# A change to a kernel

A Trainium2 kernel in raw Bass. Each change is traced through the code before it is run; then its result is given, and at the end why.

## The inputs

From the reference program:

~~~python
kernel_name = 'mk_conv_attn_hybrid_d2_conv_nhwc128_r4_824e5c'
~~~

The reference program's inputs, by name, type and shape:

~~~text
x: float32 [16, 16, 16, 32]
L0_conv_w_qkv: float32 [32, 384]
L0_conv_w_out: float32 [128, 32]
L0_conv_b_out: float32 [32]
L0_conv_g_ln: float32 [32]
L0_conv_b_ln: float32 [32]
L1_attn_Wq: float32 [32, 32]
L1_attn_Wk: float32 [32, 32]
L1_attn_Wv: float32 [32, 32]
L1_ffn_W: float32 [32, 32]
L1_ffn_V: float32 [32, 32]
L1_ffn_gamma: float32 [32]
L1_ffn_beta: float32 [32]
~~~

## The kernel

This version passes the check below. Parts that the changes do not touch are left out, as marked.

~~~python
from contextlib import ExitStack
import numpy as np
import concourse.bass as bass
from concourse import mybir
ALU = mybir.AluOpType
ACT = mybir.ActivationFunctionType
F32 = mybir.dt.float32
BF16 = mybir.dt.bfloat16
I32 = mybir.dt.int32
AX_X = mybir.AxisListType.X
P = 128
def conv_attn_rnn(nc, x, w_qkv, w_out, b_out, g_ln, b_ln, w_q, w_k, w_v, w_ffn, v_ffn, gamma, beta, out):
    B, HH, WW, C = x.shape
    T = HH * WW
    G = P // C
    R = B // G
    HALVES = T // P
    HEADS = w_out.shape[0] // C
    TW = HALVES * P
    RC = G * HALVES * C
    ATTN_SCALE = float(C) ** -0.5
# ... lines 22 to 34 stand in the diff
            return ctx.enter_context(nc.sbuf_tensor(name, shape, dt))
        def sem(name):
            return ctx.enter_context(nc.semaphore(name))
        bank = [ctx.enter_context(nc.psum_tensor(f"bank{i}", [P, 512], F32)) for i in range(8)]
        x_tok = sb("x_tok", [P, R, HALVES, G, C])
        wqkv4 = sb("wqkv4", [P, 3 * P])
        wqk4_b = sb("wqk4_b", [P, 2 * P], BF16)
        wout_sb = sb("wout_sb", [P, C])
        wout_sum = sb("wout_sum", [P, 1])
        wout_c = sb("wout_c", [P, C])
        wout_bd = sb("wout_bd", [P, HEADS, C])
# ... lines 46 to 58 left out
        vT_bd = sb("vT_bd", [P, P])
        score_bd = sb("score_bd", [P, P])
        ident = sb("ident", [P, P])
        ident_b = sb("ident_b", [P, P], BF16)
        rep_id = sb("rep_id", [C, G, C])
        negid_b = sb("negid_b", [P, P], BF16)
# ... lines 65 to 77 left out
        xnT = sb("xnT", [P, R, TW])
        xnT_b = sb("xnT_b", [P, R, TW], BF16)
        xn1 = sb("xn1", [P, R, HALVES, G, C + 1])
        xb = sb("xb", [P, R, G * HALVES, C])
        qmax_b = sb("qmax_b", [P, R, HALVES, G, HEADS], BF16)
        kmax_b = sb("kmax_b", [P, R, G], BF16)
        qshift = sb("qshift", [P, R, P], BF16)
        kshift = sb("kshift", [P, R, P], BF16)
# ... lines 86 to 90 left out
        z4 = sb("z4", [P, R, G * HALVES, HEADS * C])
        z = sb("z", [P, R, G * HALVES, C])
        zg = sb("zg", [P, R, G * HALVES, C])
        sq = sb("sq", [P, 3, R, G * HALVES, C])
        ln_sum = sb("ln_sum", [P, 3, R, G * HALVES])
        ln_mean = sb("ln_mean", [P, 3, R, G * HALVES])
        ln_ve = sb("ln_ve", [P, 3, R, G * HALVES])
        ln_rs = sb("ln_rs", [P, 3, R, G * HALVES])
        t1 = sb("t1", [P, R, G * HALVES, C])
        tc = sb("tc", [P, 2, R, G * HALVES, C])
        tn = sb("tn", [P, 2, R, HALVES, G, C])
        tnT = sb("tnT", [P, R, TW])
# ... lines 103 to 112 stand in the diff
        tn2T = sb("tn2T", [P, R, TW])
        wxT = sb("wxT", [P, R, TW])
        bn_stats = sb("bn_stats", [P, R, 6])
        bn_mv = sb("bn_mv", [P, 2])
        bn_in = sb("bn_in", [P, 2])
        bn_tot = sb("bn_tot", [P, 2])
        bn_sc = sb("bn_sc", [P, 8])
        wxn = sb("wxn", [P, STRIDE, R, CHUNKS])
        ys = sb("ys", [P, R, CHUNKS, STRIDE])
        warm = sb("warm", [P, WARM, R, CHUNKS])
        out_tok = sb("out_tok", [P, R, HALVES, G, C])
        diff = sb("diff", [P, R, CHUNKS - 1])
        worst = sb("worst", [P, 2])
        again = sb("again", [1, 1], I32)
        state = sb("state", [P, R, STRIDE])
# ... lines 128 to 135 left out
        s_rows = sem("s_rows")
# ... lines 137 to 153 left out
        s_negA = sem("s_negA")
        s_shA = sem("s_shA")
        s_qk = sem("s_qk")
        s_expA = sem("s_expA")
        s_gram = sem("s_gram")
        s_gramS = sem("s_gramS")
# ... lines 160 to 162 left out
        s_z4 = sem("s_z4")
# ... lines 164 to 170 left out
        s_T = sem("s_T")
        s_tnT = sem("s_tnT")
        s_tnTb = sem("s_tnTb")
        s_u = sem("s_u")
        s_uT = sem("s_uT")
        s_uTb = sem("s_uTb")
        s_v1 = sem("s_v1")
        s_maxB = sem("s_maxB")
        s_redB = sem("s_redB")
        s_negB = sem("s_negB")
        s_shB = sem("s_shB")
# ... lines 182 to 187 stand in the diff
        s_wx = sem("s_wx")
        s_wxS = sem("s_wxS")
        s_bnin = sem("s_bnin")
        s_bnp = sem("s_bnp")
        s_bnve = sem("s_bnve")
# ... lines 193 to 200 stand in the diff
        s_worst = sem("s_worst")
        s_votes = sem("s_votes")
        s_flag = sem("s_flag")
        s_mm = sem("s_mm")
        s_state = sem("s_state")
        s_kept = sem("s_kept")
# ... lines 207 to 212 stand in the diff
        block = ctx.enter_context(nc.Block())
        @block.sync
        def _(sp):
            for r in range(R):
                for h in range(HALVES):
                    sp.dma_start(x_tok[:, r, h], batches(x, r, h)).then_inc(s_x[r], 16)
            sp.dma_start(wout_sb[:], w_out).then_inc(s_wout, 16)
            sp.dma_start(brow[C:C + 1, :], b_out.rearrange("(a c) -> a c", a=1)).then_inc(s_wout, 16)
            def store(time):
                for r in range(R):
                    sp.wait_ge(s_fin, time * R + r + 1)
# ... lines 224 to 231 left out
        def _(pool):
            count = [0]
            def link(ins):
                count[0] += 1
                ins.then_inc(s_pool, 1)
# ... lines 237 to 240 left out
            link(pool.memset(ident[:], 0.0))
            select(ident[:], ALU.not_equal, 1.0, 0, [[-1, P]]).then_inc(s_ident, 1)
# ... lines 243 to 251 left out
            def gn_cast(r):
                pool.wait_ge(s_xnT, r + 1)
                pool.tensor_copy(xnT_b[:, r], xnT[:, r]).then_inc(s_xnTb, 1)
# ... lines 255 to 281 left out
            def heads(r):
                pool.wait_ge(s_z4, G * (r + 1))
                link(pool.tensor_tensor(z4[:, r, :, 0:2 * C], z4[:, r, :, 0:2 * C], z4[:, r, :, 2 * C:4 * C], ALU.add))
                pool.tensor_tensor(z[:, r], z4[:, r, :, 0:C], z4[:, r, :, C:2 * C], ALU.add).then_inc(s_z, 1)
                pool.wait_ge(s_z, r + 1)
                pool.tensor_tensor(zg[:, r], z[:, r], gln_bc[:, None, :].broadcast_to([P, 8, C]),
                                   ALU.mult).then_inc(s_zg, 1)
# ... lines 289 to 291 left out
            def cast(src, dst, ready, done, r):
                pool.wait_ge(ready, r + 1)
                pool.tensor_copy(dst[:, r], src[:, r]).then_inc(done, 1)
            def casts(r):
                cast(tnT, tnT_b, s_tnT, s_tnTb, r)
                cast(uT, uT_b, s_uT, s_uTb, r)
            for r in range(2):
                heads(r)
                power(0, r)
                power(1, r)
            heads(2)
# ... lines 303 to 305 left out
            heads(3)
# ... lines 307 to 316 left out
            pool.memset(state[:, :, 0:STRIDE - 1], 0.0).then_inc(s_kept, 1)
            with step_by_step(pool):
                with pool.Fori(0, CHUNKS) as j:
                    pool.wait_ge(s_state, (j + 1) * STRIDE + 1)
                    pool.tensor_copy(ys[:, :, bass.ds(j, 1), :], state[:, :, None, :]).then_inc(s_kept, 1)
        @block.scalar
        def _(act):
# ... lines 324 to 326 left out
            for n, w in enumerate((gamma, beta)):
                at = 3 * P + 5 * C + n
                act.dma_start(w_raw[:, at:at + 1], w.rearrange("(c a) -> c a", a=1)).then_inc(s_wraw, 16)
            act.dma_start(gln_bc[:], g_ln.partition_broadcast(P)).then_inc(s_lnp, 16)
            act.dma_start(bln_bc[:], b_ln.partition_broadcast(P)).then_inc(s_lnp, 16)
            def evac(dst, src, ready, n, done):
                act.wait_ge(ready, n)
                act.copy(dst, src).then_inc(done, 1)
            evac(wqkv4[:], bank[0][:, 0:3 * P], s_rep, 1, s_wqkv4)
            evac(small4[:], bank[1][:, 0:5 * C + 2], s_rep, 2, s_small4)
            for r in range(R):
                evac(xn1[:, r, :, :, 0:C], bank[4 + r][:, 0:256].rearrange("p (h g c) -> p h g c", h=2, g=G),
                     s_xnk, r + 1, s_xn1)
            def exp_a(r):
                for g in range(G):
                    act.wait_ge(s_qk, r * G + g + 1)
                    act.activation(eqk[:, r, g], bank[g][:], ACT.Exp).then_inc(s_expA, 1)
            def square(n, src, r):
                act.wait_ge(s_sqin[n], r + 1)
                act.activation(sq[:, n, r], src[:, r], ACT.Square).then_inc(s_sq[n], 1)
            def square_z(r):
                act.wait_ge(s_z, r + 1)
                act.activation(sq[:, 0, r], z[:, r], ACT.Square).then_inc(s_sq[0], 1)
            def gram_out(r):
                evac(gram[:, r], bank[4][0:C + 1, :], s_gram, r + 1, s_gramS)
            def project(r):
                evac(tnT[:, r], bank[5][:, 0:TW], s_T, r + 1, s_tnT)
# ... lines 354 to 359 stand in the diff
                    act.activation(probsT[:, r, g], bank[g][:, 0:3 * P], ACT.Exp).then_inc(s_expB, 1)
            def finish(r):
                evac(tn2T[:, r], bank[4][:, 0:TW], s_T2, r + 1, s_tn2T)
                evac(wxT[:, r], bank[4][:, 0:TW], s_wx, r + 1, s_wxS)
            def square_1(r):
                square(1, tc[:, 0], r)
            def square_2(r):
                square(2, tc[:, 1], r)
            exp_a(0)
# ... lines 369 to 418 stand in the diff
            def link(ins):
                count[0] += 1
                ins.then_inc(s_dve, 1)
                dve.wait_ge(s_dve, count[0])
            dve.memset(qshift[:], 0.0)
            dve.memset(kshift[:], 0.0)
            dve.memset(sshift[:], 0.0)
            dve.memset(ones_f[:], 1.0)
            dve.memset(xn1[:, :, :, :, C:], 1.0)
            dve.memset(proj[:], 0.0).then_inc(s_rows, 1)
            dve.wait_ge(s_rows, 1)
            dve.wait_ge(s_ident, 1)
            dve.tensor_copy(ident_b[:], ident[:])
            link(dve.tensor_scalar(negid_b[:], ident[:], -1.0, None, ALU.mult))
            def gn_stats_of(r):
                dve.wait_ge(s_xT, r + 1)
                link(dve.bn_stats(gn_stats[:, r], bank[4 + r][:, 0:TW]))
                link(dve.bn_aggr(gn_mv[:, r], gn_stats[:, r]))
                dve.tensor_scalar(gn_ve[:, r:r + 1], gn_mv[:, r, 1:2], EPS, None, ALU.add).then_inc(s_gnve, 1)
            def gn_apply(r):
                dve.wait_ge(s_gnrs, r + 1)
                dve.tensor_scalar(xnT[:, r], bank[4 + r][:, 0:TW], gn_mv[:, r, 0:1], gn_rs[:, r:r + 1],
# ... lines 441 to 443 left out
            dve.tensor_copy(wqk4_b[:], wqkv4[:, 0:2 * P]).then_inc(s_wqkb, 1)
# ... lines 445 to 451 left out
            def weights():
# ... lines 453 to 465 left out
                dve.tensor_tensor(small_bd[:], small4[:, 0:5 * C].rearrange("p (n c) -> p n c", n=5)[:, :, None, :]
                                  .broadcast_to([P, 5, G, C]), blockmask[:, None].broadcast_to([P, 5, G, C]),
                                  ALU.mult).then_inc(s_wprep, 1)
                link(dve.tensor_reduce(bsum[C:C + 1, :], brow[C:C + 1, :], AX_X, ALU.add))
                link(dve.tensor_scalar(bsum[C:C + 1, :], bsum[C:C + 1, :], 1.0 / C, None, ALU.mult))
                link(dve.tensor_scalar(proj[C:C + 1, 0:C], brow[C:C + 1, :], bsum[C:C + 1, 0:1], None, ALU.subtract))
                link(dve.memset(proj[C:C + 1, P:P + 1], 1.0))
                dve.wait_ge(s_wpe, 2)
                dve.tensor_copy(proj[0:C, 0:P], bank[3][0:C, 0:P]).then_inc(s_wev, 1)
                dve.wait_ge(s_wpe, 3)
                dve.tensor_scalar(score_bd[:], bank[2][:, 0:P], ATTN_SCALE, None, ALU.mult)
# ... lines 477 to 483 stand in the diff
                    dve.wait_ge(s_maxA, r * G + g + 1)
                    dve.tensor_reduce(qmax_b[:, r, :, g, :],
                                      bank[g][:, 0:256].rearrange("p (h e d) -> p h e d", h=2, d=C), AX_X, ALU.max)
# ... lines 487 to 494 stand in the diff
                    dve.wait_ge(s_ctx, 2 * r + half + 1)
                    ins = dve.reciprocal(ksum_r[:, r, 2 * half:2 * half + 2], m[half][:, :, P])
                link(ins)
                for g in range(G):
                    ins = dve.scalar_tensor_tensor(
                        out=ctxo[:, r, g, 0:P], in0=m[g // 2][:, g % 2, 0:P], scalar=ksum_r[:, r, g:g + 1],
# ... lines 501 to 508 stand in the diff
                    link(dve.reciprocal(rq, o[:, :, P:P + HEADS]))
                    dve.tensor_tensor(z4[:, r].rearrange("p (h g) (e c) -> p g h e c", h=2, e=HEADS)[:, g],
                                      o[:, :, 0:P].rearrange("p h (e c) -> p h e c", e=HEADS),
                                      rq[:, :, :, None].broadcast_to([P, 2, HEADS, C]), ALU.mult).then_inc(s_z4, 1)
            def bc(t):
                return t[:, :, None].broadcast_to([P, G * HALVES, C])
            def variance(n, r):
                dve.wait_ge(s_sq[n], r + 1)
                link(dve.tensor_reduce(ln_sum[:, n, r], sq[:, n, r], AX_X, ALU.add))
                dve.tensor_scalar(ln_ve[:, n, r], ln_sum[:, n, r], 1.0 / C, EPS, ALU.mult, ALU.add).then_inc(s_ve[n], 1)
            def center(n, src, r):
                link(dve.tensor_reduce(ln_mean[:, n, r], src[:, r], AX_X, ALU.add))
                link(dve.tensor_scalar(ln_mean[:, n, r], ln_mean[:, n, r], 1.0 / C, None, ALU.mult))
                dve.tensor_tensor(tc[:, n - 1, r], src[:, r], bc(ln_mean[:, n, r]), ALU.subtract).then_inc(s_sqin[n], 1)
# ... lines 523 to 528 left out
                dve.wait_ge(s_zg, r + 1)
                link(dve.tensor_tensor(zg[:, r], zg[:, r], bc(ln_rs[:, 0, r]), ALU.mult))
                dve.wait_ge(s_xb, r + 1)
                link(dve.tensor_tensor(t1[:, r], zg[:, r], xb[:, r], ALU.add))
                center(1, t1, r)
            def max_b(r):
                for g in range(G):
                    dve.wait_ge(s_maxB, r * G + g + 1)
                    dve.tensor_reduce(smax_b[:, r, 0, g:g + 1], bank[g][:, 0:P], AX_X, ALU.max)
                    dve.tensor_reduce(smax_b[:, r, 1, g:g + 1], bank[g][:, P:3 * P], AX_X, ALU.max).then_inc(s_redB, 1)
            def shift_b(r):
# ... lines 540 to 547 stand in the diff
                link(dve.tensor_tensor(t2[:, r], attn[:, r], t1[:, r], ALU.add))
                center(2, t2, r)
            def wx_stats(r):
                dve.wait_ge(s_wxS, r + 1)
                link(dve.bn_stats(bn_stats[:, r], wxT[:, r]))
            weights()
            max_a(0)
# ... lines 555 to 575 stand in the diff
            normalize(1, 2)
            max_b(1)
            variance(0, 3)
            shift_b(1)
            gain(3)
# ... lines 581 to 592 stand in the diff
            wx_stats(R - 1)
            link(dve.bn_aggr(bn_mv[:], bn_stats[:].rearrange("p r n -> p (r n)")))
            link(dve.tensor_copy(bn_in[:, 0:1], bn_mv[:, 0:1]))
            dve.scalar_tensor_tensor(out=bn_in[:, 1:2], in0=bn_mv[:, 0:1], scalar=bn_mv[:, 0:1], in1=bn_mv[:, 1:2],
                                     op0=ALU.mult, op1=ALU.add).then_inc(s_bnin, 1)
            dve.wait_ge(s_bnp, 1)
            link(dve.tensor_copy(bn_tot[:], bank[6][:, 0:2]))
            link(dve.tensor_tensor(bn_sc[:, 2:3], bn_tot[:, 0:1], bn_tot[:, 0:1], ALU.mult))
            link(dve.tensor_tensor(bn_sc[:, 3:4], bn_tot[:, 1:2], bn_sc[:, 2:3], ALU.subtract))
            dve.tensor_scalar(bn_sc[:, 0:1], bn_sc[:, 3:4], EPS, None, ALU.add).then_inc(s_bnve, 1)
            dve.wait_ge(s_bnrs, 1)
# ... lines 604 to 610 stand in the diff
                for r in range(R):
                    dve.wait_ge(s_yT, time * R + r + 1)
                    dve.tensor_tensor(
                        out_tok[:, r].rearrange("p h g c -> p (h g c)"), bank[4 + r][:, 0:TW],
                        t2[:, r].rearrange("p k c -> p (k c)"), ALU.add).then_inc(s_fin, 1)
            dve.memset(state[:, :, STRIDE - 1:], 0.0).then_inc(s_state, 1)
            residual(0)
            link(dve.tensor_tensor(diff[:], warm[:, WARM - 1, :, 1:], ys[:, :, 0:CHUNKS - 1, STRIDE - 1], ALU.subtract))
            link(dve.tensor_tensor(diff[:], diff[:], diff[:], ALU.mult))
            link(dve.tensor_reduce(worst[:, 0:1], diff[:].rearrange("p r j -> p (r j)"), AX_X, ALU.max))
            dve.tensor_scalar(worst[:, 1:2], worst[:, 0:1], AGREE ** 2, None, ALU.is_gt).then_inc(s_worst, 1)
# ... lines 622 to 627 left out
        def _(pe):
            def rows(t, g):
                return t[C * g:C * (g + 1)]
# ... lines 631 to 635 left out
            for r in range(R):
                pe.wait_ge(s_x[r], 16 * HALVES)
                for h in range(HALVES):
                    ins = pe.transpose(bank[4 + r][:, h * P:(h + 1) * P], x_tok[:, r, h].rearrange("p g c -> p (g c)"),
                                       ident[:])
                ins.then_inc(s_xT, 1)
            for r in range(R):
                pe.wait_ge(s_xnT, r + 1)
                for h in range(HALVES):
                    ins = pe.transpose(bank[4 + r][:, h * P:(h + 1) * P], xnT[:, r, h * P:(h + 1) * P], ident[:])
                ins.then_inc(s_xnk, 1)
            pe.wait_ge(s_wqkv4, 1)
            pe.transpose(bank[2][:, 0:C], wqkv4[0:C, 2 * P:3 * P], ident[0:C, 0:C]).then_inc(s_wpe, 1)
            pe.wait_ge(s_wev, 1)
            pe.wait_ge(s_wprep, 1)
            pe.matmul(bank[3][0:C, 0:P], wv_t[:], wout_bd[:].rearrange("p h c -> p (h c)"),
                      start=True, stop=True).then_inc(s_wpe, 1)
            pe.wait_ge(s_wprep, 2)
            bd = [small_bd[:, n].rearrange("p g c -> p (g c)") for n in range(5)]
            pe.matmul(bank[2][:, 0:P], bd[0], bd[1], start=True, stop=True)
            for n in range(3):
                ins = pe.transpose(bank[2][:, (n + 1) * P:(n + 2) * P], bd[2 + n], ident[:])
            ins.then_inc(s_wpe, 1)
            def max_a(r):
                if r == 0:
# ... lines 661 to 671 stand in the diff
                    pe.matmul(bank[g][:, 256:512], rows(wqk4_b, g)[:, P:2 * P], rows(xnT_b, g)[:, r, :],
                              start=True, stop=True).then_inc(s_maxA, 1)
            def neg_a(r):
                if r == 0:
# ... lines 676 to 694 stand in the diff
                    for h in range(HALVES):
                        pe.matmul(bank[g][:, h * P:(h + 1) * P], sel32[:, h * G + g, :], qshift[:, r],
                                  start=False, stop=True, skip_group_check=True)
                    for h in range(HALVES):
                        ins = pe.matmul(bank[g][:, 256 + h * P:256 + (h + 1) * P], sel4[:, g, :], kshift[:, r],
                                        start=False, stop=True, skip_group_check=True)
# ... lines 701 to 707 stand in the diff
                        ins = pe.matmul(bank[4][0:C + 1, g * P:(g + 1) * P], xn1[:, r, h, g, :],
                                        eqk[:, r, g, 256 + h * P:256 + (h + 1) * P], start=(h == 0), stop=(h == 1))
# ... lines 710 to 725 stand in the diff
                    ins.then_inc(s_out, 1)
            def turn(r):
                if r == 1:
                    pe.wait_ge(s_tnT, 1)
                if r == 2:
                    pe.wait_ge(s_ctxS, 2 * R)
                if r >= 2:
                    pe.wait_ge(s_shB, r - 1)
                pe.wait_ge(s_tn[0], r + 1)
                for h in range(HALVES):
                    ins = pe.transpose(bank[5][:, h * P:(h + 1) * P], tn[:, 0, r, h].rearrange("p g c -> p (g c)"),
                                       ident[:])
                ins.then_inc(s_T, 1)
            def project(r):
                if r:
                    pe.wait_ge(s_v1, r)
                pe.wait_ge(s_tnT, r + 1)
                pe.matmul(bank[6][:, 0:TW], score_bd[:], tnT[:, r], start=True, stop=True)
                for h in range(HALVES):
                    ins = pe.matmul(bank[6][:, 256 + h * P:256 + (h + 1) * P], tnT[:, r, h * P:(h + 1) * P],
                                    wvT_bd[:], start=True, stop=True)
                ins.then_inc(s_u, 1)
            def max_b(r):
# ... lines 749 to 754 left out
                else:
                    pe.wait_ge(s_expA, R * G)
                for h in range(HALVES):
                    for g in range(G):
                        pe.matmul(bank[g][:, h * P:h * P + (h + 1) * P], rows(uT_b, g)[:, r, h * P:(h + 1) * P],
                                  rows(tnT_b, g)[:, r, 0:(h + 1) * P], start=(h == 0), stop=True,
                                  skip_group_check=(h == 1))
                for g in range(G):
                    for h in range(HALVES):
                        ins = pe.matmul(bank[g][:, 2 * h * P:(2 * h + 1) * P], ident_b[:], mask_ts[:],
                                        start=False, stop=True, skip_group_check=True)
# ... lines 766 to 771 stand in the diff
                for g in range(G):
                    pe.wait_ge(s_redB, r * G + g + 1)
                    pe.matmul(bank[g][:, 256 * ks:256 * ks + TW - ks * P], rows(tnT, g)[:, r, ks * P:(ks + 1) * P],
                              rows(uT, g)[:, r, ks * P:TW], start=(ks == 0), stop=True,
                              skip_group_check=(ks == 1))
            def masks(r):
                for g in range(G):
                    for ks in range(HALVES):
                        pe.matmul(bank[g][:, 256 * ks:256 * ks + P], ident_b[:], mask_st[:],
                                  start=False, stop=True, skip_group_check=True)
            def shifts_b(r):
                pe.wait_ge(s_shB, r + 1)
                for g in range(G):
                    for ks in range(HALVES):
                        for qs in range(ks, HALVES):
                            at = 256 * ks + (qs - ks) * P
# ... lines 788 to 809 stand in the diff
                    pe.wait_ge(s_wxS, r)
                for h in range(HALVES):
                    ins = pe.transpose(bank[4][:, h * P:(h + 1) * P], tn[:, 1, r, h].rearrange("p g c -> p (g c)"),
                                       ident[:])
                ins.then_inc(s_T2, 1)
            def ffn(r):
                pe.wait_ge(s_tn2T, r + 1)
                pe.matmul(bank[4][:, 0:TW], wT_bd[:], tn2T[:, r], start=True, stop=True).then_inc(s_wx, 1)
# ... lines 818 to 836 stand in the diff
            turn(1)
            project(1)
# ... lines 839 to 845 stand in the diff
            masks(0)
# ... lines 847 to 905 stand in the diff
                                           ys[:, r, js].rearrange("p j m -> p (j m)"), ident[:])
                    ins.then_inc(s_yT, 1)
            back(0)
            pe.wait_ge(s_worst, 1)
            pe.matmul(bank[0][0:1, 0:1], worst[:, 1:2], ones_f[:], start=True, stop=True).then_inc(s_votes, 1)
# ... lines 911 to 919 stand in the diff
_INS = ["x", "L0_conv_w_qkv", "L0_conv_w_out", "L0_conv_b_out", "L0_conv_g_ln", "L0_conv_b_ln", "L1_attn_Wq",
        "L1_attn_Wk", "L1_attn_Wv", "L1_ffn_W", "L1_ffn_V", "L1_ffn_gamma", "L1_ffn_beta"]
def kernel(**inputs):
    import concourse.bacc as _bacc
    from concourse.bass_utils import run_bass_kernel_spmd as _run
    nc = _bacc.Bacc("TRN2", target_bir_lowering=False, num_devices=1)
    arrays, args = {}, []
    for name in _INS:
        a = np.ascontiguousarray(inputs[name])
        arrays[f"in_{name}_dram"] = a
        args.append(nc.dram_tensor(f"in_{name}_dram", a.shape, mybir.dt.from_np(a.dtype), kind="ExternalInput").ap())
    shape = np.asarray(inputs["x"]).shape
# ... lines 932 to 935 left out
~~~

## The check

Each version is built for the chip and then run in the instruction-level simulator with its race detector on. The run must end, and the outputs must be finite and agree with the reference within bounds. A version can fail by a data race, a semaphore race, a deadlock, NaN or inf, wrong values, a read of memory that it has not written, or a refusal by the build. The simulator fills memory that was never written with NaN and refuses most reads of bytes that still belong to an earlier tile.

## Change 1, to the kernel above

~~~diff
--- before.py
+++ after.py
@@ -22,13 +22,11 @@
     MASKED = -1e30
     EPS = 1e-5
     assert (P, G, R, HALVES, HEADS) == (128, 4, 4, 2, 4)
-    STRIDE = 4
+    STRIDE = 8
     CHUNKS = T // STRIDE
     WARM = 12
-    LEAD = WARM // STRIDE
+    LEAD = -(-WARM // STRIDE)
     STEPS = WARM + STRIDE
-    CHAINS = 2
-    RPC = R // CHAINS
     AGREE = 2.0 ** -20
     with ExitStack() as ctx:
         def sb(name, shape, dt=F32):
@@ -103,10 +101,11 @@
         tnT_b = sb("tnT_b", [P, R, TW], BF16)
         uT = sb("uT", [P, R, TW])
         uT_b = sb("uT_b", [P, R, TW], BF16)
-        v1 = sb("v1", [P, R, HALVES, G, C + 1])
+        v1 = sb("v1", [P, R, HALVES, G, 2 * C])
         smax_b = sb("smax_b", [P, R, HALVES, G], BF16)
         sshift = sb("sshift", [P, R, P], BF16)
         probsT = eqk[:, :, :, 0:3 * P]
+        pvT = z4[:].rearrange("p r k c -> p r (k c)")[:, :, 0:2 * TW].rearrange("p r (b t) -> p r b t", b=2)
         psum_r = sb("psum_r", [P, R, G * HALVES])
         attn = sb("attn", [P, R, G * HALVES, C])
         t2 = sb("t2", [P, R, G * HALVES, C])
@@ -182,6 +181,8 @@
         s_st = sem("s_st")
         s_expB = sem("s_expB")
         s_pv = sem("s_pv")
+        s_pvT = sem("s_pvT")
+        s_pvk = sem("s_pvk")
         s_attn = sem("s_attn")
         s_T2 = sem("s_T2")
         s_tn2T = sem("s_tn2T")
@@ -193,8 +194,8 @@
         s_bnrs = sem("s_bnrs")
         s_wxn = sem("s_wxn")
         s_zero = sem("s_zero")
-        s_pre = [sem(f"s_pre{c}") for c in range(CHAINS)]
-        s_y = [sem(f"s_y{c}") for c in range(CHAINS)]
+        s_pre = sem("s_pre")
+        s_y = sem("s_y")
         s_yT = sem("s_yT")
         s_fin = sem("s_fin")
         s_stored = sem("s_stored")
@@ -207,6 +208,9 @@
         def batches(dram, r, h):
             rows = dram.rearrange("(g r) (h q) w c -> r h (q w) g c", g=G, h=HALVES)
             return rows[r, h]
+        def place(s):
+            at = (s - WARM) // STRIDE
+            return (s - WARM) % STRIDE, at, max(0, -at)
         def step_by_step(engine):
             engine.wait_ge(s_flag, 1)
             return engine.If(engine.value_load(again[0:1, 0:1], min_val=0, max_val=P) > 0)
@@ -354,6 +358,8 @@
                 evac(uT[:, r], bank[6][:, 0:TW], s_u, r + 1, s_uT)
                 evac(v1[:, r, :, :, 0:C], bank[6][:, 256:512].rearrange("p (h g c) -> p h g c", h=2, g=G),
                      s_u, r + 1, s_v1)
+            def values_out(r):
+                evac(pvT[:, r], bank[7][:].rearrange("p (b t) -> p b t", b=2), s_pv, 2 * (r + 1), s_pvT)
             def exp_b(r):
                 for g in range(G):
                     act.wait_ge(s_st, r * G + g + 1)
@@ -369,50 +375,53 @@
             gram_out(0)
             for r in range(1, R):
                 exp_a(r)
-                square_z(r - 1)
-                if r == R - 1:
+                if r < R - 1:
+                    gram_out(r)
+                    square_z(r - 1)
+                    square_1(r - 1)
+                else:
+                    square_z(r - 1)
                     project(0)
                     project(1)
-                gram_out(r)
-                if r < R - 1:
-                    square_1(r - 1)
+                    gram_out(r)
             square_z(3)
             square_1(2)
             exp_b(0)
             project(2)
             square_1(3)
             exp_b(1)
+            values_out(0)
+            project(3)
             square_2(0)
-            project(3)
             exp_b(2)
+            values_out(1)
+            finish(0)
             square_2(1)
-            finish(0)
             exp_b(3)
+            values_out(2)
+            finish(1)
             square_2(2)
-            finish(1)
+            values_out(3)
+            finish(2)
             square_2(3)
-            finish(2)
             finish(3)
             for s in range(STEPS):
-                j0 = max(0, LEAD - s // STRIDE)
-                for c in range(CHAINS):
-                    rr = slice(c * RPC, (c + 1) * RPC)
-                    dst = warm[:, s, rr, j0:] if s < WARM else ys[:, rr, :, s - WARM]
-                    if s == 0:
-                        act.wait_ge(s_wxn, 1)
-                        src = wxn[:, 0, rr, 0:CHUNKS - j0]
-                    else:
-                        act.wait_ge(s_pre[c], s)
-                        src = bank[2 * c + s % 2][:, 0:RPC * CHUNKS].rearrange("p (r j) -> p r j", r=RPC)[:, :, j0:]
-                    if s == 0 and c == 0:
-                        act.wait_ge(s_rows, 2)
-                    act.activation(dst, src, ACT.Sigmoid).then_inc(s_y[c], 1)
+                m, at, j0 = place(s)
+                dst = warm[:, s, :, j0:] if s < WARM else ys[:, :, :, s - WARM]
+                if s == 0:
+                    act.wait_ge(s_rows, 2)
+                    act.wait_ge(s_wxn, 1)
+                    src = wxn[:, m, :, 0:CHUNKS - j0]
+                else:
+                    act.wait_ge(s_pre, s)
+                    src = bank[s % 2][:, 0:R * CHUNKS].rearrange("p (r j) -> p r j", r=R)[:, :, j0:]
+                act.activation(dst, src, ACT.Sigmoid).then_inc(s_y, 1)
             with step_by_step(act):
                 with act.Fori(0, CHUNKS) as j:
                     act.wait_ge(s_kept, j + 1)
                     for m in range(STRIDE):
                         act.wait_ge(s_mm, j * STRIDE + (m + 1))
-                        act.activation(state[:, :, m], bank[m][:, 0:R], ACT.Sigmoid).then_inc(s_state, 1)
+                        act.activation(state[:, :, m], bank[m % 4][:, 0:R], ACT.Sigmoid).then_inc(s_state, 1)
         @block.vector
         def _(dve):
             count = [0]
@@ -477,7 +486,8 @@
                 dve.tensor_copy(wvT_bd[:], bank[2][:, P:2 * P])
                 dve.tensor_copy(wT_bd[:], bank[2][:, 2 * P:3 * P])
                 dve.tensor_copy(vT_bd[:], bank[2][:, 3 * P:4 * P]).then_inc(s_wev, 1)
-                dve.memset(v1[:, :, :, :, C:], 1.0)
+                dve.memset(v1[:, :, :, :, C + 1:], 0.0)
+                dve.memset(v1[:, :, :, :, C:C + 1], 1.0)
                 dve.memset(warm[:, :, :, 0:LEAD], 0.0).then_inc(s_rows, 1)
             def max_a(r):
                 for g in range(G):
@@ -487,8 +497,8 @@
                     dve.tensor_reduce(kmax_b[:, r, g:g + 1], bank[g][:, 256:512], AX_X, ALU.max).then_inc(s_redA, 1)
             def shift_a(r):
                 dve.wait_ge(s_negA, r + 1)
-                dve.tensor_copy(qshift[0:32, r], bank[7][0:32, 0:P])
-                dve.tensor_copy(kshift[0:G, r], bank[7][0:G, P:2 * P]).then_inc(s_shA, 1)
+                dve.tensor_copy(qshift[0:32, r], bank[5][0:32, 384:])
+                dve.tensor_copy(kshift[0:G, r], bank[6][0:G, 384:]).then_inc(s_shA, 1)
             def contexts(r):
                 m = [bank[5 + half][:, 0:272].rearrange("p (g n) -> p g n", g=2) for half in range(2)]
                 for half in range(2):
@@ -501,8 +511,8 @@
                         in1=blockmask[:].rearrange("p h c -> p (h c)"), op0=ALU.mult, op1=ALU.mult)
                     if g % 2:
                         ins.then_inc(s_ctxS, 1)
-            def heads(r):
-                for g in range(G):
+            def heads(r, gs):
+                for g in gs:
                     dve.wait_ge(s_out, r * G + g + 1)
                     o = bank[(7, 4)[g % 2]][:, 0:264].rearrange("p (h n) -> p h n", h=2)
                     rq = qsum_r[:, r, g].rearrange("p (h e) -> p h e", h=2)
@@ -540,8 +550,8 @@
                 dve.wait_ge(s_negB, r + 1)
                 dve.tensor_copy(sshift[0:8, r], bank[5][0:8, 0:P]).then_inc(s_shB, 1)
             def attend(r):
-                dve.wait_ge(s_pv, r + 1)
-                pv = bank[7][:, 0:264].rearrange("p (k n) -> p k n", n=C + 1)
+                dve.wait_ge(s_pvk, r + 1)
+                pv = bank[7][:].rearrange("p (k n) -> p k n", n=2 * C)
                 link(dve.reciprocal(psum_r[:, r], pv[:, :, C]))
                 dve.tensor_tensor(attn[:, r], pv[:, :, 0:C], bc(psum_r[:, r]), ALU.mult).then_inc(s_attn, 1)
                 dve.wait_ge(s_attn, r + 1)
@@ -555,21 +565,22 @@
             shift_a(0)
             for r in range(R):
                 if r >= 1:
-                    heads(r - 1)
+                    heads(r - 1, (0, 1))
+                if r + 1 < R:
+                    max_a(r + 1)
+                    shift_a(r + 1)
+                if r >= 1:
+                    heads(r - 1, (2, 3))
                 if r >= 2:
                     normalize(1, r - 2)
-                if r + 1 < R:
-                    max_a(r + 1)
+                contexts(r)
                 if r >= 1:
                     variance(0, r - 1)
-                if r + 1 < R:
-                    shift_a(r + 1)
-                contexts(r)
                 if 1 <= r < R - 1:
                     gain(r - 1)
                     variance(1, r - 1)
             max_b(0)
-            heads(3)
+            heads(3, range(G))
             shift_b(0)
             gain(2)
             variance(1, 2)
@@ -581,12 +592,11 @@
             variance(1, 3)
             normalize(1, 3)
             for r in range(R):
-                attend(r)
                 if r + 2 < R:
                     max_b(r + 2)
+                    shift_b(r + 2)
+                attend(r)
                 variance(2, r)
-                if r + 2 < R:
-                    shift_b(r + 2)
                 normalize(2, r)
                 if r >= 1:
                     wx_stats(r - 1)
@@ -604,7 +614,8 @@
             link(dve.tensor_tensor(bn_sc[:, 4:5], bn_sc[:, 1:2], gam4, ALU.mult))
             link(dve.tensor_tensor(bn_sc[:, 5:6], bn_tot[:, 0:1], bn_sc[:, 4:5], ALU.mult))
             link(dve.tensor_tensor(bn_sc[:, 6:7], bet4, bn_sc[:, 5:6], ALU.subtract))
-            for m in range(STRIDE):
+            for s in range(STRIDE):
+                m = place(s)[0]
                 dve.tensor_scalar(wxn[:, m], wxT[:].rearrange("p r (j m) -> p m r j", m=STRIDE)[:, m],
                                   bn_sc[:, 4:5], bn_sc[:, 6:7], ALU.mult, ALU.add).then_inc(s_wxn, 1)
             def residual(time):
@@ -661,11 +672,11 @@
                     pe.wait_ge(s_wqkb, 1)
                     pe.wait_ge(s_small4, 1)
                     pe.wait_ge(s_wev, 3)
-                else:
-                    pe.wait_ge(s_expA, r * G)
                 pe.wait_ge(s_xnTb, r + 1)
                 for h in range(HALVES):
                     for g in range(G):
+                        if r and h == 0:
+                            pe.wait_ge(s_expA, (r - 1) * G + g + 1)
                         pe.matmul(bank[g][:, h * P:(h + 1) * P], rows(xnT_b, g)[:, r, h * P:(h + 1) * P],
                                   rows(wqk4_b, g)[:, 0:P], start=True, stop=True)
                 for g in range(G):
@@ -676,19 +687,18 @@
                     pe.wait_ge(s_xn1, R)
                     pe.wait_ge(s_const, 2)
                 pe.wait_ge(s_redA, G * (r + 1))
-                pe.matmul(bank[7][0:32, 0:P], qmax_b[:, r].rearrange("p h g e -> p (h g e)"), negid_b[:],
+                pe.matmul(bank[5][0:32, 384:], qmax_b[:, r].rearrange("p h g e -> p (h g e)"), negid_b[:],
                           start=True, stop=True)
-                pe.matmul(bank[7][0:G, P:2 * P], kmax_b[:, r], negid_b[:], start=True, stop=True).then_inc(s_negA, 1)
+                pe.matmul(bank[6][0:G, 384:], kmax_b[:, r], negid_b[:], start=True, stop=True).then_inc(s_negA, 1)
             def queries(r):
                 for g in range(G):
                     pe.wait_ge(s_redA, r * G + g + 1)
                     pe.matmul(bank[g][:, 0:256], rows(wqkv4, g)[:, 0:P], rows(xnT, g)[:, r, :],
                               start=True, stop=True)
-            def keys(r):
-                for h in range(HALVES):
-                    for g in range(G):
-                        pe.matmul(bank[g][:, 256 + h * P:256 + (h + 1) * P], rows(xnT, g)[:, r, h * P:(h + 1) * P],
-                                  rows(wqkv4, g)[:, P:2 * P], start=False, stop=True, skip_group_check=True)
+            def keys(r, h):
+                for g in range(G):
+                    pe.matmul(bank[g][:, 256 + h * P:256 + (h + 1) * P], rows(xnT, g)[:, r, h * P:(h + 1) * P],
+                              rows(wqkv4, g)[:, P:2 * P], start=False, stop=True, skip_group_check=True)
             def shifts_a(r):
                 pe.wait_ge(s_shA, r + 1)
                 for g in range(G):
@@ -701,7 +711,7 @@
                     ins.then_inc(s_qk, 1)
             def grams(r):
                 if r:
-                    pe.wait_ge(s_z4, G * r)
+                    pe.wait_ge(s_z4, G * (r - 1) + 2 if r + 1 < R else G * r)
                 for g in range(G):
                     pe.wait_ge(s_expA, r * G + g + 1)
                     for h in range(HALVES):
@@ -710,16 +720,20 @@
                 ins.then_inc(s_gram, 1)
             def contexts(r):
                 pe.wait_ge(s_gramS, r + 1)
+                if r + 1 < R:
+                    pe.wait_ge(s_shA, r + 2)
                 for g in range(G):
                     ins = pe.matmul(bank[5 + g // 2][:, 136 * (g % 2):136 * (g % 2) + P + 1],
                                     gram[:, r, g * P:(g + 1) * P], proj[:], start=True, stop=True)
                     if g % 2:
                         ins.then_inc(s_ctx, 1)
-            def outs(r):
-                for g in range(G):
+            def outs(r, gs):
+                for g in gs:
                     pe.wait_ge(s_ctxS, 2 * r + g // 2 + 1)
                     if r * G + g >= 2:
                         pe.wait_ge(s_z4, r * G + g - 1)
+                    if g == 3 and r + 2 < R:
+                        pe.wait_ge(s_gramS, r + 2)
                     for h in range(HALVES):
                         ins = pe.matmul(bank[(7, 4)[g % 2]][:, h * 132:(h + 1) * 132], eqk[:, r, g, h * P:(h + 1) * P],
                                         ctxo[:, r, g, :], start=True, stop=True)
@@ -766,6 +780,7 @@
                     ins.then_inc(s_maxB, 1)
             def neg_b(r):
                 pe.wait_ge(s_redB, G * (r + 1))
+                pe.wait_ge(s_tnT, min(r + 2, R))
                 pe.matmul(bank[5][0:8, 0:P], smax_b[:, r].rearrange("p h g -> p (h g)"), negid_b[:],
                           start=True, stop=True).then_inc(s_negB, 1)
             def scores(r, ks):
@@ -788,22 +803,26 @@
                             ins = pe.matmul(bank[g][:, at:at + P], sel8[:, qs * G + g, :], sshift[:, r],
                                             start=False, stop=True, skip_group_check=True)
                     ins.then_inc(s_st, 1)
-            def values(r):
+            def values(r, b):
                 if r:
                     pe.wait_ge(s_attn, r)
                 else:
                     pe.wait_ge(s_z4, G * R)
                 pe.wait_ge(s_v1, r + 1)
-                for g in range(G):
+                for g in (2 * b, 2 * b + 1):
                     pe.wait_ge(s_expB, r * G + g + 1)
-                    for qs in range(HALVES):
-                        k = qs * G + g
-                        o = bank[7][:, k * (C + 1):(k + 1) * (C + 1)]
-                        for ks in range(qs + 1):
-                            at = 256 * ks + (qs - ks) * P
-                            ins = pe.matmul(o, probsT[:, r, g, at:at + P], v1[:, r, ks, g, :],
-                                            start=(ks == 0), stop=(ks == qs))
+                    for ks in range(HALVES):
+                        ins = pe.matmul(bank[7][64 * (g % 2):64 * (g % 2) + 64, b * TW + ks * P:(b + 1) * TW],
+                                        v1[:, r, ks, g, :], probsT[:, r, g, 256 * ks:TW + ks * P],
+                                        start=(ks == 0), stop=(ks == 1))
                 ins.then_inc(s_pv, 1)
+            def values_back(r):
+                pe.wait_ge(s_pvT, r + 1)
+                for h in range(HALVES):
+                    for b in range(2):
+                        ins = pe.transpose(bank[7][:, (2 * h + b) * P:(2 * h + b + 1) * P],
+                                           pvT[:, r, b, h * P:(h + 1) * P], ident[:])
+                ins.then_inc(s_pvk, 1)
             def turn_2(r):
                 pe.wait_ge(s_tn[1], r + 1)
                 if r:
@@ -818,19 +837,25 @@
             max_a(0)
             queries(0)
             neg_a(0)
-            keys(0)
+            keys(0, 0)
+            keys(0, 1)
             shifts_a(0)
             for r in range(R):
                 if r >= 1:
-                    outs(r - 1)
+                    outs(r - 1, (0, 1))
                 if r + 1 < R:
                     max_a(r + 1)
                     grams(r)
                     queries(r + 1)
                     neg_a(r + 1)
+                    outs(r - 1, (2,) if r else ())
+                    keys(r + 1, 0)
+                    outs(r - 1, (3,) if r else ())
                     contexts(r)
-                    keys(r + 1)
+                    keys(r + 1, 1)
                     shifts_a(r + 1)
+                else:
+                    outs(r - 1, (2, 3))
             turn(0)
             grams(3)
             project(0)
@@ -839,7 +864,7 @@
             pe.wait_ge(s_v1, 2)
             contexts(3)
             max_b(0)
-            outs(3)
+            outs(3, range(G))
             scores(0, 0)
             neg_b(0)
             scores(0, 1)
@@ -847,59 +872,61 @@
             shifts_b(0)
             for r in range(R):
                 if r >= 1:
-                    values(r - 1)
+                    values(r - 1, 0)
                 if r + 1 < R:
                     max_b(r + 1)
+                if r >= 1:
+                    values(r - 1, 1)
                 if r + 2 < R:
                     turn(r + 2)
                 if r >= 2:
                     turn_2(r - 2)
                 if r + 1 < R:
                     scores(r + 1, 0)
+                if r + 1 < R:
+                    neg_b(r + 1)
+                if r >= 1:
+                    values_back(r - 1)
                 if r + 2 < R:
                     project(r + 2)
                 if r >= 2:
                     ffn(r - 2)
                 if r + 1 < R:
-                    neg_b(r + 1)
                     scores(r + 1, 1)
                     masks(r + 1)
                     shifts_b(r + 1)
-            values(3)
+            values(3, 0)
+            values(3, 1)
+            values_back(3)
             for r in range(2, R):
                 turn_2(r)
                 ffn(r)
             pe.wait_ge(s_bnin, 1)
             pe.matmul(bank[6][:, 0:2], groupavg[:].rearrange("p g c -> p (g c)"), bn_in[:],
                       start=True, stop=True).then_inc(s_bnp, 1)
-            def part(c, s):
-                return bank[2 * c + s % 2][:, 0:RPC * CHUNKS].rearrange("p (r j) -> p r j", r=RPC)
-            def inputs(c, s):
-                j0 = max(0, LEAD - s // STRIDE)
+            def part(s):
+                return bank[s % 2][:, 0:R * CHUNKS].rearrange("p (r j) -> p r j", r=R)
+            def inputs(s):
+                m, at, j0 = place(s)
                 if s >= 3:
-                    pe.wait_ge(s_y[c], s - 1)
+                    pe.wait_ge(s_y, s - 1)
                 if s < STRIDE:
                     pe.wait_ge(s_wxn, s + 1)
-                at = s // STRIDE - LEAD
-                pe.matmul(part(c, s)[:, :, j0:], ident[:], wxn[:, s % STRIDE, c * RPC:(c + 1) * RPC, j0 + at:CHUNKS + at],
-                          start=True, stop=False)
-            for c in range(CHAINS):
-                inputs(c, 1)
+                pe.matmul(part(s)[:, :, j0:], ident[:], wxn[:, m, :, j0 + at:CHUNKS + at], start=True, stop=False)
+            inputs(1)
             for s in range(1, STEPS):
-                j0 = max(0, LEAD - s // STRIDE)
-                for c in range(CHAINS):
-                    pe.wait_ge(s_y[c], s)
-                    rr = slice(c * RPC, (c + 1) * RPC)
-                    src = warm[:, s - 1, rr, j0:] if s <= WARM else ys[:, rr, :, s - 1 - WARM]
-                    pe.matmul(part(c, s)[:, :, j0:], vT_bd[:], src, start=False, stop=True).then_inc(s_pre[c], 1)
-                    if s + 1 < STEPS:
-                        inputs(c, s + 1)
+                j0 = place(s)[2]
+                src = warm[:, s - 1, :, j0:] if s <= WARM else ys[:, :, :, s - 1 - WARM]
+                pe.wait_ge(s_y, s)
+                pe.matmul(part(s)[:, :, j0:], vT_bd[:], src, start=False, stop=True).then_inc(s_pre, 1)
+                if s + 1 < STEPS:
+                    inputs(s + 1)
             def back(time):
                 for r in range(R):
                     if time:
                         pe.wait_ge(s_fin, R)
                     else:
-                        pe.wait_ge(s_y[r // RPC], STEPS)
+                        pe.wait_ge(s_y, STEPS)
                     for h in range(HALVES):
                         js = slice(h * CHUNKS // 2, (h + 1) * CHUNKS // 2)
                         ins = pe.transpose(bank[4 + r][:, h * P:(h + 1) * P],
@@ -911,9 +938,9 @@
             with step_by_step(pe):
                 with pe.Fori(0, CHUNKS) as j:
                     for m in range(STRIDE):
-                        pe.matmul(bank[m][:, 0:R], ident[:], wxn[:, m, :, bass.ds(j, 1)], start=True, stop=False)
+                        pe.matmul(bank[m % 4][:, 0:R], ident[:], wxn[:, m, :, bass.ds(j, 1)], start=True, stop=False)
                         pe.wait_ge(s_state, j * STRIDE + (m + 1))
-                        pe.matmul(bank[m][:, 0:R], vT_bd[:], state[:, :, (m + STRIDE - 1) % STRIDE],
+                        pe.matmul(bank[m % 4][:, 0:R], vT_bd[:], state[:, :, (m + STRIDE - 1) % STRIDE],
                                   start=False, stop=True).then_inc(s_mm, 1)
                 pe.wait_ge(s_kept, CHUNKS + 1)
                 back(1)
~~~

### Trace

1. The diff, in order.
- Constants: `STRIDE` 4→8, so `CHUNKS`=32, `LEAD`=2, `STEPS`=20; `CHAINS` and `RPC` go.
- `v1` widens to 2*C=64; `pvT` is a view of `z4`.
- Semaphores `s_pvT` and `s_pvk` are new; `s_pre` and `s_y` become single.
- `place(s)` is new.
- ScalarE: `values_out`, reordered calls, single-chain scan, `bank[m % 4]` in the fallback.
- VectorE: split memset of `v1`, `shift_a` from banks 5/6, `heads(r, gs)`, `attend` on 64-wide groups, reordered loops, `wxn` order.
- TensorE: per-g wait in `max_a`, `neg_a` to banks 5/6, split `keys` and `outs`, new waits in `grams`, `contexts`, `outs`, `neg_b`, transposed `values`, `values_back`, new scan and fallback.

2. Scan indices. `place(0)`: at=-2, m=4, j0=2. `place(4)`: at=-1, m=0, j0=1. `place(12)`: at=0, m=0, j0=0. `place(19)`: m=7. `inputs(1)` reads `wxn[:, 5, :, 0:30]` into columns 2:32, 30 against 30. The `wxn` writer goes through m=4,5,6,7,0,1,2,3 and the wait `s_wxn, s + 1` matches. At s=4 the source is `warm[:, 3, :, 1:]`; column 1 was never written by a step, but `memset(warm[:, :, :, 0:LEAD], 0.0)` covers columns 0 and 1. At s=12 column 0 is zero as well. ScalarE waits `s_rows, 2` before the first `s_y`, so TensorE is ordered behind the memset. Token mapping: chunk 2 starts at token 4 (m=4, chunk 0), 12 before 16. Chunk 1 starts at token 0 with zero state, which is exact.

3. Scan banks. 4*32=128 columns in `bank[s % 2]`. Can `inputs(s)` overwrite what ScalarE still reads? Step s-2 has been read when `s_y` is s-1, which is the wait for s>=3. For s=1 and 2 the banks were last read by `exp_b(3)`, and `values(3, b)` waited on all `s_expB`. The start clears the bits over the bank, and the second matmul covers the same columns, so it adds. Closed.

4. Agreement test. `warm` at step 11 has at=-1, m=7; column j matches `ys[:, :, j-1, 7]`, the slice in `diff`. Warm-up is still 12 and chunk starts are a subset of the earlier ones. In the fallback, before `bank[m % 4]` is restarted at m, the previous wait gave `s_state` >= 8j+m, so steps up to m-2 are finished and the m-4 read is done. `back` takes 16 chunks of 8 = 128 columns.

5. Space. `v1` grows from 4224 to 8192 B; `warm` falls from 12288 to 6144 B; `state` adds 64 B. Net smaller.

6. `pvT` over `z4`. Row r takes 512 of 1024 elements. Is `z4` still read when `values_out(0)` writes? VectorE writes it before `s_z4`; the pool's last shown read produces `s_z`. ScalarE runs `square_z(3)`, waiting `s_z` 4, before any `values_out`. Closed for the printed users.

7. `values`. Stationary operand [128,64]; ks=0 streams 0:256 into `b*256:(b+1)*256`, ks=1 streams 256:384 into the upper 128. The probability layout `256 * ks + (qs - ks) * P` gives the same query halves. Output partitions start at 0 or 64. The start of g even clears quadrants 0-1, g odd clears 2-3; the Trainium skill's PSUM page gives the zero region as bank × written quadrants, bits only. When b=1 starts, b=0 is complete and its data stays. ks=1 adds where ks=0 set the bits. Is the narrower stop a problem for the group check? The group was opened with start over a superset and the second matmul has no `skip_group_check`. The element-level behaviour is right; how the check keeps groups is not shown, so this stays a residual risk.

8. Contents. `v1` column C is ones and C+1: zeros, both memsets early on VectorE, ahead of increments that TensorE waits on. All 128 rows of bank 7 are thus written and finite. `values_back` puts (h,b) at column (2h+b)*128, with g%2 at 64 within it, so k=4h+2b+g%2=h*G+g, as `attend` expects, with the sum at column C.

9. Bank 7 order. `values(r, b)` waits `s_attn` r; for r=0 `s_z4` 16. `values_out` waits `s_pv` 2(r+1), two increments per r. `values_back` waits `s_pvT`, `attend` waits `s_pvk`. No writer meets a reader.

10. Banks 5/6 in the first phase. `neg_a(r+1)` waits `s_redA` 4(r+2), after VectorE's `contexts(r-1)` in that strict FIFO. TensorE `contexts(r)` waits `s_shA` r+2, so `shift_a(r+1)` has read. Columns 0:272 and 384:512 are disjoint. For r=3, `turn(0)` follows `outs(2, (2, 3))`, which waited `s_ctxS` 6, so `contexts(2)` is finished. `neg_a(0)` has `s_xn1` R.

11. Bank 4. `grams(r)` for r<3 waits `s_z4` 4(r-1)+2, exactly the g=1 output read. Then g=3 of `outs(r-1)` waits `s_gramS` r+1, the evacuation of `grams(r)`. At r=3 `grams(3)` waits 12, after all of `outs(2)`. `outs(3)` g=1 follows `contexts(3)`, which waited `s_gramS` 4. Bank 7: `s_z4` n-1 covers output n-2.

12. Banks 0-3. `max_a(r)` per g waits the exponential of r-1 on that bank. `queries` waits `s_redA`; `keys` in two halves then write with clear bits. The `outs` and `contexts` between them use banks 4-7.

13. Deadlock, middle trip r=2. TensorE: `outs(1,(0,1))`, `max_a(3)`, `grams(2)` (needs `s_z4` 6, given by `heads(1, (0, 1))`), `neg_a(3)`, outs 2, outs 3 (needs `gram_out(2)`, which ScalarE now runs before `square_z(1)`), `contexts(2)`. With the old ScalarE order `square_z(1)` would need outs 3; the new order removes that cycle. At r=3 ScalarE runs `square_z(2)` first, but `outs(2)` needs no `s_gramS` 4.

14. Deadlock, second phase. `neg_b(1)` waits `s_tnT` 3: `turn(2)` precedes it, and ScalarE's `project(2)` evacuates `tnT` before waiting `s_u`. `neg_b(2)` waits 4: `turn(3)` precedes it, and `values_out(0)` has `s_pv` 2 before `turn(3)`. VectorE: `max_b(2)`, `shift_b(2)`, then `attend(0)`, fed by `values_back(0)`. At r=2 `ffn(0)` needs `finish(0)`, after `values_out(1)`, whose inputs are already issued. At the tail `values(3, 0)` needs `s_attn` 3, `values_out(3)` follows `square_2(2)`, and `turn_2(3)` needs `square_2(3)`, after `finish(2)`. No cycle. The left-out waits in `max_b` are not judged.

15. Bank 5 later: `neg_b(r)` after `turn(r+1)` is held by the `s_tnT` wait; `turn(r)` waits `s_shB` r-1; `neg_b(3)` follows `shifts_b(2)`, which waited `s_shB` 3. Closed.

16. Weighing. No certain fault was found. The riskiest new access is the bank 7 round trip through the `z4` alias, closed by `act.wait_ge(s_z, r + 1)` in `square_z(3)` and by `dve.wait_ge(s_pvk, r + 1)`. The remaining doubt is the narrower closing matmul of step 7. The forecast is a pass.

Verdict before the run: it passes the check (chance of passing: 84 in 100).

### Result

The version passed the check.

## Why change 1 passed

A near version deadlocked:

~~~text
DeadlockException: Deadlock detected!
simulate(): machine quiescent with 41 timeline(s) still parked — deadlock:
  core 0 I-1294: parked on SemWait { wait: SyncWait { sync_type: semaphore, id: 138, ant_name: Some("s_z4"), wait_mode: sem_ge_imm, wait_value: Some(4), wait_reg: None }, receive_overhead_ns: 12 }
  core 0 I-193: parked on SemWait { wait: SyncWait { sync_type: semaphore, id: 138, ant_name: Some("s_z4"), wait_mode: sem_ge_imm, wait_value: Some(4), wait_reg: None }, receive_overhead_ns: 35 }
  core 0 I-336: parked on SemWait { wait: SyncWait { sync_type: semaphore, id: 139, ant_name: Some("s_z"), wait_mode: sem_ge_imm, wait_value: Some(1), wait_reg: None }, receive_overhead_ns: 8 }
[cut]
~~~

From that version to this one:

~~~diff
--- before.py
+++ after.py
@@ -360,6 +360,5 @@
                      s_u, r + 1, s_v1)
             def values_out(r):
-                for b in range(2):
-                    evac(pvT[:, r, b], bank[7][:, b * TW:(b + 1) * TW], s_pv, 2 * r + b + 1, s_pvT)
+                evac(pvT[:, r], bank[7][:].rearrange("p (b t) -> p b t", b=2), s_pv, 2 * (r + 1), s_pvT)
             def exp_b(r):
                 for g in range(G):
@@ -377,11 +376,13 @@
             for r in range(1, R):
                 exp_a(r)
-                square_z(r - 1)
-                if r == R - 1:
+                if r < R - 1:
+                    gram_out(r)
+                    square_z(r - 1)
+                    square_1(r - 1)
+                else:
+                    square_z(r - 1)
                     project(0)
                     project(1)
-                gram_out(r)
-                if r < R - 1:
-                    square_1(r - 1)
+                    gram_out(r)
             square_z(3)
             square_1(2)
@@ -711,5 +712,5 @@
             def grams(r):
                 if r:
-                    pe.wait_ge(s_z4, G * r)
+                    pe.wait_ge(s_z4, G * (r - 1) + 2 if r + 1 < R else G * r)
                 for g in range(G):
                     pe.wait_ge(s_expA, r * G + g + 1)
@@ -732,4 +733,6 @@
                     if r * G + g >= 2:
                         pe.wait_ge(s_z4, r * G + g - 1)
+                    if g == 3 and r + 2 < R:
+                        pe.wait_ge(s_gramS, r + 2)
                     for h in range(HALVES):
                         ins = pe.matmul(bank[(7, 4)[g % 2]][:, h * 132:(h + 1) * 132], eqk[:, r, g, h * P:(h + 1) * P],
@@ -815,5 +818,5 @@
                 ins.then_inc(s_pv, 1)
             def values_back(r):
-                pe.wait_ge(s_pvT, 2 * (r + 1))
+                pe.wait_ge(s_pvT, r + 1)
                 for h in range(HALVES):
                     for b in range(2):
~~~

The tightest spot is the first-phase loop, where TensorE now issues `outs(r - 1, (2,)...)` and `outs(r - 1, (3,)...)` after `grams(r)`. `grams(1)` may wait only for the bank 4 output of g=1: `G * (r - 1) + 2 if r + 1 < R else G * r` gives 2.

The near version kept `G * r`, which is 4. Only g=0 and g=1 had been issued, so `s_z4` stopped at 2. The message shows two waits on `s_z4` 4, likely `grams(1)` and the pool's `heads(0)`, and one on `s_z` 1, likely `square_z(0)`.

Lowering the wait alone is not enough. g=3 also writes bank 4, so `if g == 3 and r + 2 < R: pe.wait_ge(s_gramS, r + 2)` holds it until `gram_out` has read the bank. That wait would close a cycle if ScalarE ran `square_z(r - 1)` first, since it needs all four heads. Therefore `gram_out(r)` precedes `square_z(r - 1)` for r < R - 1.

At r=3 the old order is safe, because all of `outs(2, ...)` is issued before `grams(3)` and needs no `s_gramS` 4. The rule comes from the code: each queue issues in order, so a wait cannot count on an increment fed by its own later instructions.

On a chip. No chip run of this version is shown, and a pass in the simulator leaves that open.

The trace in hindsight. The forecast was right. Step 13 decided it: it found `s_z4` 6 for `grams(2)` met by `heads(1, (0, 1))`, and saw that the old ScalarE order would form a cycle with the new `s_gramS` wait. It did not spell out that the old `G * r` wait alone would stop the machine.

Step 11 is false at one trip: "`grams(r)` for r<3 waits `s_z4` 4(r-1)+2" holds only for r=1 and 2; at r=0 `if r:` skips the wait.

The pass settles step 7's doubt about the narrower closing matmul for this build and simulator. Step 6 was limited to printed users of `z4`, and step 14 left `max_b`'s unprinted waits open; the run showed no fault there.

To carry over. When a group of instructions is split around a consumer on the same in-order queue, recompute each wait's count from what is already issued, then check that any new bank-protecting wait does not close a cycle through another engine's order.
